# A change to a kernel

A Trainium2 kernel in Tile. Each change is traced through the code before it is run; then its result is given, and at the end why.

## The inputs

From the reference program:

~~~python
kernel_name = 'mk_adaln_d1_jaxref_r4_9c84b6'
~~~

The reference program's inputs, by name, type and shape:

~~~text
L0_attn_X: float32 [4, 512, 512]
L0_attn_W_in: float32 [1536, 512]
L0_attn_b_in: float32 [1536]
L0_attn_W_out: float32 [512, 512]
L0_attn_b_out: float32 [512]
L0_ffn_gate_w: float32 [64, 512]
L0_ffn_gu_w: float32 [64, 256, 512]
L0_ffn_dp_w: float32 [64, 512, 128]
L0_ffn_sh_gate_w: float32 [128, 512]
L0_ffn_sh_up_w: float32 [128, 512]
L0_ffn_sh_down_w: float32 [512, 128]
L0_ffn_sh_gate1_w: float32 [1, 512]
L0_c: float32 [4, 512]
L0_wmod: float32 [512, 3072]
~~~

## The kernel

This version passes the check below. Parts that the changes do not touch are left out, as marked.

~~~python
from contextlib import ExitStack
import concourse.bass as bass
from concourse import mybir
from concourse.masks import make_identity
from concourse._compat import with_exitstack
F32 = mybir.dt.float32
FR = mybir.dt.float32r
F16 = mybir.dt.float16
BF = mybir.dt.bfloat16
I32 = mybir.dt.int32
U32 = mybir.dt.uint32
AF = mybir.ActivationFunctionType
ALU = mybir.AluOpType
AX = mybir.AxisListType
PSUM = bass.MemoryType.PSUM
DRAM = bass.MemoryType.DRAM
P = 128
D = 512
KC = 4
NT = 2048
NB = 4
NE = 64
ROW = 528
CAPS = [384] * 4 + [336] * 4 + [304] * 8 + [288] * 8 + [272] * 8 + [256] * 32
@with_exitstack
def adaln_block_kernel(ctx, tc, A, out, caps=CAPS, dbg=None):
    nc = tc.nc
    V, S, G, T = nc.vector, nc.scalar, nc.gpsimd, nc.tensor
    dma = nc.sync.dma_start
    dram = ctx.enter_context(tc.tile_pool(name="dram", bufs=1, space=DRAM))
    keep = ctx.enter_context(tc.tile_pool(name="keep", bufs=1))
# ... lines 32 to 40 stand in the diff
    V.memset(ones, 1.0)
    mhalf = keep.tile([P, 2], F32, name="mhalf")
    V.memset(mhalf, -0.5)
    iota_e = keep.tile([P, NE], F32, name="iota_e")
    iota_r = keep.tile([P, P], F16, name="iota_r")
    iota_p = keep.tile([P, 1], F32, name="iota_p")
    lo_code = keep.tile([P, P, 8], F16, name="lo_code")
    hi_code = keep.tile([P, 3, NE, 8], F16, name="hi_code")
    cnt = keep.tile([P, NE], F32, name="cnt")
    with tc.tile_pool(name="ini", bufs=1) as ini:
        it = ini.tile([P, 3, NE, 8], I32, name="it")
        G.iota(it.rearrange("p a b c -> p (a b c)")[:, :P], [[1, P]], base=0, channel_multiplier=0)
        V.tensor_copy(iota_r, it.rearrange("p a b c -> p (a b c)")[:, :P])
        V.tensor_copy(iota_e, it.rearrange("p a b c -> p (a b c)")[:, :NE])
        V.tensor_copy(lo_code, iota_r[:, :, None].broadcast_to([P, P, 8]))
        G.iota(it, [[1, 3], [-32, NE], [0, 8]], base=32 * (NE - 1), channel_multiplier=0)
        V.tensor_copy(hi_code, it)
        ip = ini.tile([P, 1], I32, name="ip")
        G.iota(ip, [[1, 1]], base=0, channel_multiplier=1)
        V.tensor_copy(iota_p, ip)
    V.tensor_scalar(cnt, iota_e, -4096.0, 4096.0 * (NE - 1), ALU.mult, ALU.add)
    upper = keep.tile([P, P], F16, name="upper")
    V.tensor_scalar(upper, iota_r, iota_p, None, ALU.is_gt)
    onesh = keep.tile([P, P], F16, name="onesh")
# ... lines 65 to 68 left out
    pad_row = keep.tile([P, 1], F32, name="pad_row")
    V.tensor_scalar(pad_row, iota_p, float(NT + 1), None, ALU.add)
    er_f = keep.tile([P, NE], F32, name="er_f")
    er_i = keep.tile([1, NE], I32, name="er_i")
    caps_f = keep.tile([P, NE], F32, name="caps_f")
    dma(caps_f, A["caps"].broadcast_to([P, NE]))
    olist = keep.tile([P, 2, NE], F32, name="olist")
    nov = keep.tile([1, 1], I32, name="nov")
    turn_f = keep.tile([P, 1], F32, name="turn_f")
    V.memset(turn_f, 0.0)
    idx = keep.tile([P, 3, NE], I32, name="idx")
# ... lines 80 to 83 left out
    def split(hi, lo, src, he, le):
        (S.copy if he is S else he.tensor_copy)(hi, src)
        le.tensor_tensor(lo, src, hi.bitcast(F32), ALU.subtract)
    def mm3(ps, pairs):
        n = len(pairs)
        for i, (lh, ll, rh, rl) in enumerate(pairs):
            T.matmul(ps, lh, rh, start=i == 0, stop=False)
            T.matmul(ps, lh, rl, start=False, stop=False)
            T.matmul(ps, ll, rh, start=False, stop=i == n - 1)
# ... lines 93 to 98 stand in the diff
        sm = c1.enter_context(tc.tile_pool(name="small", bufs=3))
        big = c1.enter_context(tc.tile_pool(name="big", bufs=5))
        front = c1.enter_context(ExitStack())
        WB = front.enter_context(tc.tile_pool(name="front1", bufs=1, side="right"))
        wk = front.enter_context(tc.tile_pool(name="front2", bufs=2, side="right"))
        def pair(nm):
            t = big.tile([P, 2, KC, 256], FR, name=nm, tag="big")
            return t[:, 0], t[:, 1]
        def staged(nm, src):
            t = big.tile([P, KC, D], F32, name=nm, tag="big")
            dma(t, src.rearrange("(k p) n -> p k n", p=P))
            return t
        def row(j, b):
            r = (WB if j < 2 else W).tile([P, D], F32, name=f"row{j}_{b}", tag=f"row{j}")
            dma(r, rows_d[j][b:b + 1].broadcast_to([P, D]))
            return r
        cT = WB.tile([P, KC, NB], F32, name="cT")
        dma(cT, A["cT"].rearrange("(k p) b -> p k b", p=P))
        cs = WB.tile([P, KC, NB], F32, name="cs")
        S.activation(cs, cT, AF.Silu)
# ... lines 119 to 124 left out
            ps = pm.tile([P, D], F32, name=f"psm{j}", tag="pm")[:NB]
# ... lines 126 to 145 left out
        ps = mod_part(0, ms[0])
        V.tensor_copy(sa_r, ps)
        ps = mod_part(1, ms[1])
# ... lines 149 to 157 left out
        def w_in(j):
            jsl = slice(j * D, (j + 1) * D)
            raw = staged(f"wi{j}", A["WinT"][:, jsl])
# ... lines 161 to 184 left out
        def w_out():
            raw = staged("wo", A["WoutT"])
            for k in range(KC):
                split(OH[:, k], OL[:, k], raw[:, k], S, V)
            raw = wk.tile([P, KC, 65], F32, name="graw", tag="hf")
            dma(raw, A["gT"].rearrange("(k p) n -> p k n", p=P))
            split(gH, gL, raw, S, V)
        accT = pq.tile([P, 3, NE], F32, name="accT", tag="pq")
        def rope(t, cst, nm):
            a = wk.tile([P, 2, P], F32, name="ra" + nm, tag="ra")
            tv = t[:, :256].rearrange("p (a d) -> p a d", a=2)
            G.tensor_tensor(a, tv, cst[:, 0:1].broadcast_to([P, 2, P]), ALU.mult)
            s = wk.tile([P, 2, P], F32, name="rs" + nm, tag="rs")
            G.tensor_tensor(s[:, 0], tv[:, 1], cst[:, 1], ALU.mult)
            G.tensor_tensor(s[:, 1], tv[:, 0], cst[:, 2], ALU.mult)
            G.tensor_tensor(tv, a, s, ALU.add)
        hs, rg, kvs, qs, ac, h2s, th, rl, pos, sel = {}, {}, {}, {}, {}, {}, {}, {}, {}, {}
        def h_prep(b, u):
            mv = sm.tile([P, 2, 2], F32, name=f"mv{b}{u}", tag="mv")
            xs = []
            for i in range(2):
                t = b * 4 + u * 2 + i
                if t not in x_pre:
                    load_x(t)
                x = x_pre[t]
                bs = sm.tile([P, 6], F32, name=f"bs{t}", tag="bs")
                V.bn_stats(bs, x)
                V.bn_aggr(mv[:, i], bs)
                xs.append(x)
            ve = sm.tile([P, 2], F32, name=f"ve{b}{u}", tag="ve")
            V.tensor_scalar(ve, mv[:, :, 1], 1e-5, None, ALU.add)
            rs = sm.tile([P, 2], F32, name=f"rstd{b}{u}", tag="rstd")
            G.tensor_tensor(rs, ve, mhalf[:, :2], ALU.pow)
            hH, hL = hs[b, u] = pair(f"h{b}{u}")
# ... lines 219 to 225 stand in the diff
                ps = pt.tile([P, 2, 256], F32, name=f"psh{b}{u}{kk}", tag="pt")
                hf = wk.tile([P, 2, 256], F32, name=f"hf{b}{u}{kk}", tag="hf")
                for q in range(2):
                    k = kk * 2 + q
                    for i in range(2):
                        T.transpose(ps[:, q, i * P:(i + 1) * P], ns[i][:, k * P:(k + 1) * P], ident)
                    S.activation(hf[:, q], ps[:, q], AF.Identity, scale=col[:, 1, k, b:b + 1], bias=col[:, 0, k, b:b + 1])
                split(hH[:, kk * 2:kk * 2 + 2], hL[:, kk * 2:kk * 2 + 2], hf, S, V)
            if (b, u) != (0, 0):
                residual(b, u, xs, ns)
            return b, u, xs, ns
        def residual(b, u, xs, ns):
            if b not in rg:
                rg[b] = row(0, b), row(1, b)
            rg1, rg0 = rg[b]
            for i in range(2):
                t = b * 4 + u * 2 + i
                q1 = wk.tile([P, D], F32, name=f"q1{t}", tag="q1")
                G.tensor_tensor(q1, xs[i], rg0, ALU.add)
                G.tensor_tensor(ns[i], ns[i], rg1, ALU.mult)
                G.tensor_tensor(q1, q1, ns[i], ALU.add)
                dma(base_d[t * P:(t + 1) * P], q1)
        def proj(b, i, j):
            ps = pq.tile([P, D], F32, name=f"ps{j}{b}{i}", tag="pq")
            hH, hL = hs[b, i // 2]
            tsl = slice(i % 2 * P, i % 2 * P + P)
# ... lines 252 to 259 stand in the diff
            rope(kt, cst, f"k{b}{i}")
            vt = wk.tile([P, D], F32, name=f"vt{b}{i}", tag="vt")
            V.tensor_tensor(vt, proj(b, i, 2), b_in[:, 2 * D:], ALU.add)
            sq = wk.tile([P, D], BF, name=f"sq{b}{i}", tag="sq", bufs=1)
            ss = sm.tile([P, 1], F32, name=f"ss{b}{i}", tag="ss")
            S.activation(sq, kt, AF.Square, accum_out=ss)
            sc = sm.tile([P, 1], F32, name=f"sc{b}{i}", tag="sc")
            V.tensor_scalar(sc, ss, 1e-24, None, ALU.max)
# ... lines 268 to 290 stand in the diff
                    k = kk * 2 + q
                    for i in range(2):
# ... lines 293 to 298 stand in the diff
            for i in range(2):
                t = t0 + i
                tsl = slice(i * P, (i + 1) * P)
                ps = pq.tile([P, D], F32, name=f"pso{t}", tag="pq")
                mm3(ps, [(yH[:, k, tsl], yL[:, k, tsl], OH[:, k], OL[:, k]) for k in range(KC)])
                base = tk.tile([P, D], F32, name=f"base{t}", tag="base")
                dma(base, base_d[t * P:(t + 1) * P])
                h2 = h2s[t] = tk.tile([P, ROW], F32, name=f"h2{t}", tag="h2", bufs=4)
                x1 = h2[:, :D]
                V.tensor_tensor(x1, ps, rga, ALU.mult)
                V.tensor_tensor(x1, x1, base, ALU.add)
                dma(x1_d[t * P:(t + 1) * P], x1)
                bs = sm.tile([P, 6], F32, name=f"bt{t}", tag="bs")
                V.bn_stats(bs, x1)
                m2 = sm.tile([P, 2], F32, name=f"m2{t}", tag="m2")
                V.bn_aggr(m2, bs)
                v2 = sm.tile([P, 1], F32, name=f"v2{t}", tag="v2")
                V.tensor_scalar(v2, m2[:, 1:2], 1e-5, None, ALU.add)
                r2 = sm.tile([P, 1], F32, name=f"r2{t}", tag="r2")
                G.tensor_tensor(r2, v2, mhalf[:, :1], ALU.pow)
                mr = sm.tile([P, 1], F32, name=f"mr{t}", tag="mr")
                V.scalar_tensor_tensor(mr, m2[:, 0:1], -1.0, r2, ALU.mult, ALU.mult)
                S.activation(x1, x1, AF.Identity, scale=r2, bias=mr)
                G.tensor_tensor(x1, x1, rcb, ALU.mult)
                G.tensor_tensor(x1, x1, rsb, ALU.add)
        def route(b, u):
# ... lines 325 to 337 stand in the diff
            S.copy(lt, psl[:65])
            pl = pm.tile([P, 2, 65], F32, name=f"pl{nm}", tag="pm")
            for i in range(2):
                T.transpose(pl[:, i], lt[:, i * P:(i + 1) * P], ident[:65, :65])
            lg = sm.tile([P, 2, 65], F32, name=f"lg{nm}", tag="lg", bufs=2)
            S.copy(lg, pl)
            bsl = slice(t0, t0 + 2)
            m8 = sm.tile([P, 2, 8], F32, name=f"m8{nm}", tag="m8")
            i8 = sm.tile([P, 2, 8], U32, name=f"i8{nm}", tag="i8")
            sl = sel[b, u] = sm.tile([P, 2, NE], F16, name=f"sel{nm}", tag="sel", bufs=4)
            for i in range(2):
                V.max(m8[:, i], lg[:, i, :NE])
                V.max_index(i8[:, i], m8[:, i], lg[:, i, :NE])
                mp = sm.tile([P, NE], F32, name=f"mp{nm}{i}", tag="mp", bufs=2)
                V.match_replace(mp, m8[:, i], lg[:, i, :NE], -3.0e38)
                V.tensor_tensor(sl[:, i], mp, lg[:, i, :NE], ALU.not_equal)
            V.tensor_copy(eid_all[:, bsl], i8)
            ex = sm.tile([P, 2, 8], F32, name=f"ex{nm}", tag="ex")
            V.tensor_tensor(ex, m8, m8[:, :, 0:1].broadcast_to([P, 2, 8]), ALU.subtract)
            S.activation(ex, ex, AF.Exp)
            es = sm.tile([P, 2], F32, name=f"es{nm}", tag="es")
            V.tensor_reduce(es, ex, AX.X, ALU.add)
            V.reciprocal(es, es)
            V.tensor_tensor(w_all[:, bsl], ex, es[:, :, None].broadcast_to([P, 2, 8]), ALU.mult)
            for t in (t0, t0 + 1):
                S.copy(h2s[t][:, D:D + 8], eid_all[:, t])
                S.copy(h2s[t][:, D + 8:D + 16], w_all[:, t])
                dma(table[t * P:(t + 1) * P], h2s[t])
            sg = sm.tile([P, 2], F32, name=f"sgt{nm}", tag="sgt")
# ... lines 367 to 372 stand in the diff
                T.matmul(pp[:, 0], upper, sl[:, i], start=True, stop=True)
                T.matmul(pp[:, 1], onesh, sl[:, i], start=True, stop=True)
                V.tensor_tensor(ps_[:, i], pp[:, 0], cnt, ALU.add)
                V.tensor_tensor(cnt, pp[:, 1], cnt, ALU.add)
        def place(b, u):
            t0 = b * 4 + u * 2
            nm = f"{b}{u}"
            k8 = sm.tile([P, 2, 8], F32, name=f"k8{nm}", tag="k8")
            for i in range(2):
                ky = sm.tile([P, NE], F32, name=f"ky{nm}{i}", tag="mp", bufs=2)
                V.tensor_tensor(ky, pos[b, u][:, i], sel[b, u][:, i], ALU.mult)
                V.max(k8[:, i], ky)
            ka = key_all[:, t0:t0 + 2]
            V.tensor_copy(ka, k8)
            ki = sm.tile([P, 2, 2, 8], I32, name=f"ki{nm}", tag="ki")
            V.tensor_scalar(ki[:, 0], ka, 127, None, ALU.bitwise_and)
            V.tensor_scalar(ki[:, 1], ka, 7, None, ALU.logical_shift_right)
            kh = sm.tile([P, 2, 2, 8], F16, name=f"kh{nm}", tag="kh")
            V.tensor_copy(kh, ki)
            for i in range(2):
                t = t0 + i
                tok = sm.tile([P, 1], F32, name=f"tok{t}", tag="tok")
                V.tensor_scalar(tok, iota_p, float(t * P + 1), None, ALU.add)
                ol = sm.tile([P, P, 8], F16, name=f"ol{t}", tag="ol", bufs=1)
                V.tensor_tensor(ol, lo_code, kh[:, 0, i, None].broadcast_to([P, P, 8]), ALU.is_equal)
                S.activation(ol, ol, AF.Copy, scale=tok)
                oh = sm.tile([P, 3 * NE, 8], F16, name=f"oh{t}", tag="oh", bufs=1)
                V.tensor_tensor(oh, hi_code.rearrange("p a b c -> p (a b) c"), kh[:, 1, i, None].broadcast_to([P, 3 * NE, 8]), ALU.is_equal)
                for k in range(8):
                    T.matmul(accT.rearrange("p a b -> p (a b)"), ol[:, :, k], oh[:, :, k], start=t == 0 and k == 0, stop=t == 15 and k == 7)
        w_in(1)
# ... lines 404 to 522 stand in the diff
            def __init__(self, nm, cap, par):
# ... lines 524 to 535 stand in the diff
                        T.transpose(ps[:, k, :R], g[j][:R, k * P:(k + 1) * P], ident[:R, :R])
                    split(self.hH[:, :, j * P:j * P + R], self.hL[:, :, j * P:j * P + R], ps[:, :, :R], S, V)
                self.weigh()
            def up(self):
                nm, cap, (wH, wL) = self.nm, self.cap, self.w
                one = pq.tile([P, 2, 256], F32, name=f"pg{nm}", tag="pq") if cap <= 256 else None
                pgs = []
                for q in range(2):
                    ps = pq.tile([P, D], F32, name=f"pg{nm}{q}", tag="pq") if one is None else one[:, q]
# ... lines 545 to 551 stand in the diff
            def down(self):
                wH, wL = self.w
                iH, iL = inH[self.par], inL[self.par]
# ... lines 555 to 624 stand in the diff
        n = nc.values_load(nov[:1, :1], min_val=0, max_val=NE)
        with tc.For_i(0, n, 1):
            here = op.tile([P, NE], F32, name="here")
            V.tensor_scalar(here, iota_e, turn_f, None, ALU.is_equal)
            pick = op.tile([P, 2], F32, name="pick")
            jk = op.tile([P, NE], F32, name="ojk")
            for j in range(2):
                V.scalar_tensor_tensor(jk, here, 1.0, olist[:, j], ALU.mult, ALU.mult, accum_out=pick[:, j:j + 1])
            V.tensor_scalar(turn_f, turn_f, 1.0, None, ALU.add)
# ... lines 634 to 636 left out
            raw = op.tile([P, 1536], F32, name="oraw")
            dma(raw, A["wp"][bass.ds(e, 1)].rearrange("o p n -> (o p) n"))
            wH = op.tile([P, 1536], FR, name="owH")
            wL = op.tile([P, 1536], FR, name="owL")
            split(wH, wL, raw, S, V)
            for u in range(8):
                hH = o2.tile([P, KC, 256], FR, name=f"ohH{u}", tag="ohH")
                hL = o2.tile([P, KC, 256], FR, name=f"ohL{u}", tag="ohL")
# ... lines 645 to 648 left out
                    ps = pt.tile([P, KC, P], F32, name=f"ope{t}", tag="pt")
# ... lines 650 to 658 left out
                sil = o2.tile([P, 256], F32, name=f"osil{u}", tag="osil")
                S.activation(sil, pgs[0], AF.Silu)
                V.tensor_tensor(sil, sil, pgs[1], ALU.mult)
                iH = o2.tile([P, 256], FR, name=f"oiH{u}", tag="oiH")
                iL = o2.tile([P, 256], FR, name=f"oiL{u}", tag="oiL")
                split(iH, iL, sil, S, V)
                for j in range(2):
# ... lines 666 to 668 left out
                    V.scalar_tensor_tensor(past, eid_all[:, t], pick[:, 0:1], w_all[:, t], ALU.is_equal, ALU.mult, accum_out=wo[:, 0:1])
# ... lines 670 to 672 left out
                    kf = o2.tile([P, 2, 8], F32, name=f"okf{t}", tag="okf")
                    V.tensor_copy(kf, ki)
                    V.tensor_scalar(kf[:, 1], kf[:, 1], -1.0, float(NE - 1), ALU.mult, ALU.add)
                    V.tensor_scalar(kf[:, 0], kf[:, 0], pick[:, 1:2], None, ALU.is_ge)
                    V.scalar_tensor_tensor(past, kf[:, 1], pick[:, 0:1], kf[:, 0], ALU.is_equal, ALU.mult, accum_out=wo[:, 1:2])
                    V.tensor_tensor(wo[:, 0:1], wo[:, 0:1], wo[:, 1:2], ALU.mult)
                    ps = pm.tile([P, D], F32, name=f"opd{t}", tag="pm")
# ... lines 680 to 686 stand in the diff
            gb = fp.tile([P, D], F32, name=f"gbf{b}", tag="gb", bufs=2)
            dma(gb, rows_d[5][b:b + 1].broadcast_to([P, D]))
# ... lines 689 to 700 stand in the diff
def _lay_out(x, caps=CAPS):
    import numpy as np
    f = np.float32
    perm = np.concatenate([np.arange(0, 256, 2), np.arange(1, 256, 2), np.arange(256, 512)])
    perm3 = np.concatenate([perm, perm + 512, perm + 1024])
    inv = (f(1.0) / f(10000.0) ** (np.arange(0, 256, 2, dtype=f) / f(256))).astype(f)
    ang = np.arange(512, dtype=f)[:, None] * inv[None, :]
# ... lines 708 to 710 left out
    a = {
        "X": x["L0_attn_X"].reshape(2048, 512),
        "WinT": x["L0_attn_W_in"][perm3].T,
        "b_in": x["L0_attn_b_in"][perm3][None],
        "WoutT": x["L0_attn_W_out"].T[perm],
        "b_out": x["L0_attn_b_out"][None],
        "gT": np.concatenate([x["L0_ffn_gate_w"], x["L0_ffn_sh_gate1_w"]]).T,
        "ws": np.concatenate([np.concatenate([x["L0_ffn_sh_gate_w"], x["L0_ffn_sh_up_w"]]).T.reshape(4, 128, 256)
                              .transpose(1, 0, 2).reshape(128, 1024), x["L0_ffn_sh_down_w"].T], axis=1),
# ... lines 720 to 726 left out
def kernel(**inputs):
# ... lines 728 to 733 left out
    A = {k: nc.dram_tensor(k, v.shape, mybir.dt.from_np(v.dtype), kind="ExternalInput").ap() for k, v in arrays.items()}
# ... lines 735 to 739 left out
~~~

## The check

Each version is built for the chip and then run in the instruction-level simulator with its race detector on. The run must end, and the outputs must be finite and agree with the reference within bounds. A version can fail by a data race, a semaphore race, a deadlock, NaN or inf, wrong values, a read of memory that it has not written, or a refusal by the build. The simulator fills memory that was never written with NaN and refuses most reads of bytes that still belong to an earlier tile. Tile gives a tile its slot at its first write; tiles of one tag take their slots in the order in which the code first writes them, while other ready work may be reordered; a deadlock over slots is found when the kernel is built. The race detector takes semaphore waits and drains, with what follows from them, as order. Queue order serves between TensorE's matmuls and transposes, except in the row-tile case below; on another engine it does not order a compute instruction's write after an earlier compute instruction's read, whatever the distance. It also counts as data races, when nothing orders them, two engines on one PSUM bank and 32-partition quadrant, reads included; two matmuls from different row tiles of one tiling mode into one bank and quadrant; and two Pool instructions in which different Q7 cores both read or both write the same 16 partitions, the cores being counted from each operand's start partition. A wait on an engine's compute instruction covers its earlier compute instructions. Most reads of SBUF or PSUM bytes last written under another tensor's name are refused, padding included.

## Change 1, to the kernel above

~~~diff
--- before.py
+++ after.py
@@ -32,9 +32,8 @@
     rows_d = [dram.tile([NB, D], F32, name=f"rows{j}") for j in range(6)]
     base_d = dram.tile([NT, D], F32, name="base_d")
     x1_d = dram.tile([NT, D], F32, name="x1_d")
-    xs_d = dram.tile([NT, D], F32, name="xs_d")
     table = dram.tile([NT + P, ROW], F32, name="table")
-    acc = [dram.tile([NT + P, D], F32, name=f"acc{j}") for j in range(2)]
+    acc = dram.tile([NT + P, D], F32, name="acc")
     ident = keep.tile([P, P], F32, name="ident")
     make_identity(nc, ident)
     ones = keep.tile([P, 1], F32, name="ones")
@@ -93,6 +92,8 @@
     pq = ctx.enter_context(tc.tile_pool(name="pq", bufs=4, space=PSUM))
     pt = ctx.enter_context(tc.tile_pool(name="pt", bufs=2, space=PSUM))
     pm = ctx.enter_context(tc.tile_pool(name="pm", bufs=2, space=PSUM))
+    ctx.enter_context(tc.manual_schedule(engines={mybir.EngineType.PE}))
+    later = ctx.enter_context(ExitStack())
     with ExitStack() as c1:
         W = c1.enter_context(tc.tile_pool(name="weights", bufs=1))
         tk = c1.enter_context(tc.tile_pool(name="tail", bufs=2))
@@ -219,7 +220,7 @@
             ns = []
             for i in range(2):
                 t = b * 4 + u * 2 + i
-                n = wk.tile([P, D], F32, name=f"n{t}", tag="n")
+                n = tk.tile([P, D], F32, name=f"n{t}", tag="base") if t < 2 else wk.tile([P, D], F32, name=f"n{t}", tag="n")
                 V.tensor_scalar(n, xs[i], mv[:, i, 0:1], rs[:, i:i + 1], ALU.subtract, ALU.mult)
                 ns.append(n)
             for kk in range(2):
@@ -252,8 +253,9 @@
             jsl = slice(j * D, (j + 1) * D)
             mm3(ps, [(hH[:, k, tsl], hL[:, k, tsl], WH[:, k, jsl], WL[:, k, jsl]) for k in range(KC)])
             return ps
-        def qkv(b, i):
-            cst = wk.tile([P, 3, P], F32, name=f"cst{b}{i}", tag="cst")
+        csts = {}
+        def kv(b, i):
+            cst = csts[b, i] = wk.tile([P, 3, P], F32, name=f"cst{b}{i}", tag="cst")
             dma(cst, A["rot"][i * P:(i + 1) * P])
             kt = wk.tile([P, D], F32, name=f"kt{b}{i}", tag="kt")
             V.tensor_tensor(kt, proj(b, i, 1), b_in[:, D:2 * D], ALU.add)
@@ -268,23 +270,25 @@
             rn = sm.tile([P, 1], F32, name=f"rn{b}{i}", tag="rn")
             G.tensor_tensor(rn, sc, mhalf[:, :1], ALU.pow)
             if i == 0:
-                kvs[b] = wk.tile([P, D], F32, name=f"kvs{b}", tag="kvs", bufs=1)
+                kvs[b] = tk.tile([P, D], F32, name=f"kvs{b}", tag="kvs", bufs=1)
             V.scalar_tensor_tensor(vt if i else kvs[b], kt, rn, vt, ALU.mult, ALU.mult)
             if i:
                 G.tensor_tensor(kvs[b], kvs[b], vt, ALU.add)
+        def q(b, i):
             qt = qs[b, i] = tk.tile([P, D], F32, name=f"qt{b}{i}", tag="qt", bufs=4)
             V.tensor_tensor(qt, proj(b, i, 0), b_in[:, :D], ALU.add)
-            rope(qt, cst, f"q{b}{i}")
-            if i == 3:
+            rope(qt, csts[b, i], f"q{b}{i}")
+        def total(b):
+            if True:
                 psa = pm.tile([P, KC], F32, name=f"psa{b}", tag="pm")
                 for k in range(KC):
                     T.matmul(psa[:, k:k + 1], kvs[b][:, k * P:(k + 1) * P], ones, start=True, stop=True)
                 ac[b] = sm.tile([P, KC], F32, name=f"ac{b}", tag="ac")
                 V.tensor_copy(ac[b], psa)
-        def out_proj(b, u):
-            t0 = b * 4 + u * 2
+        ys = {}
+        def yt(b, u):
             nm = f"{b}{u}"
-            yH, yL = pair(f"y{nm}")
+            yH, yL = ys[b, u] = pair(f"y{nm}")
             for kk in range(2):
                 ps = pt.tile([P, 2, 256], F32, name=f"psy{nm}{kk}", tag="pt")
                 for q in range(2):
@@ -293,6 +297,9 @@
                         T.transpose(ps[:, q, i * P:(i + 1) * P], qs[b, u * 2 + i][:, k * P:(k + 1) * P], ident)
                     S.activation(yH[:, k], ps[:, q], AF.Copy, scale=ac[b][:, k:k + 1])
                     V.scalar_tensor_tensor(yL[:, k], ps[:, q], ac[b][:, k:k + 1], yH[:, k].bitcast(F32), ALU.mult, ALU.subtract)
+        def yo(b, u):
+            t0 = b * 4 + u * 2
+            yH, yL = ys[b, u]
             if u == 0:
                 rl[b] = row(2, b), row(3, b), row(4, b)
             rga, rcb, rsb = rl[b]
@@ -325,13 +332,12 @@
             t0 = b * 4 + u * 2
             nm = f"{b}{u}"
             tH, tL = pair(f"t{nm}")
-            for kk in range(2):
-                ps = pt.tile([P, 2, 256], F32, name=f"pst{nm}{kk}", tag="pt")
-                for q in range(2):
-                    k = kk * 2 + q
-                    for i in range(2):
-                        T.transpose(ps[:, q, i * P:(i + 1) * P], h2s[t0 + i][:, k * P:(k + 1) * P], ident)
-                split(tH[:, kk * 2:kk * 2 + 2], tL[:, kk * 2:kk * 2 + 2], ps, S, V)
+            for i in range(2):
+                ps = pt.tile([P, KC, P], F32, name=f"pst{nm}{i}", tag="pt")
+                for k in range(KC):
+                    T.transpose(ps[:, k], h2s[t0 + i][:, k * P:(k + 1) * P], ident)
+                isl = slice(i * P, (i + 1) * P)
+                split(tH[:, :, isl], tL[:, :, isl], ps, S, V)
             psl = pm.tile([P, 256], F32, name=f"psl{nm}", tag="pm")
             mm3(psl[:65], [(gH[:, k], gL[:, k], tH[:, k], tL[:, k]) for k in range(KC)])
             lt = tk.tile([65, 256], F32, name=f"lt{nm}", tag="lt", bufs=1)
@@ -367,6 +373,9 @@
             S.activation(sg, lg[:, :, 64], AF.Exp, scale=-1.0)
             V.tensor_scalar(sg, sg, 1.0, None, ALU.add)
             V.reciprocal(sg_all[:, bsl], sg)
+        def count(b, u):
+            nm = f"{b}{u}"
+            sl = sel[b, u]
             ps_ = pos[b, u] = sm.tile([P, 2, NE], F32, name=f"pos{nm}", tag="pos", bufs=4)
             for i in range(2):
                 pp = pm.tile([P, 2, NE], F32, name=f"pp{nm}{i}", tag="pm")
@@ -404,119 +413,68 @@
         w_in(2)
         dma(b_in, A["b_in"].broadcast_to([P, 3 * D]))
         late = h_prep(0, 0)
+        kv(0, 0)
+        kv(0, 1)
         w_in(0)
         scratch_rows()
         residual(*late)
-        qkv(0, 0)
-        qkv(0, 1)
         h_prep(0, 1)
+        q(0, 0)
+        q(0, 1)
+        kv(0, 2)
+        q(0, 2)
         w_out()
-        qkv(0, 2)
+        h_prep(1, 0)
+        kv(0, 3)
+        q(0, 3)
         late_rows()
-        h_prep(1, 0)
-        qkv(0, 3)
         h_prep(1, 1)
         zt = tk.tile([P, ROW], F32, name="zt", tag="h2", bufs=4)
-        tc.keep_in_program_order(V.memset(zt, 0.0))
+        V.memset(zt, 0.0)
         dma(table[NT:], zt)
-        for a in acc:
-            dma(a.rearrange("(a p) d -> p a d", p=P), zt[:, None, :D].broadcast_to([P, 17, D]))
-        for b in range(NB):
+        dma(acc[NT:], zt[:, :D])
+        for b in range(NB - 1):
             n = b + 1
-            more = n < NB
-            if more:
-                qkv(n, 0)
-            out_proj(b, 0)
-            if more:
-                qkv(n, 1)
-                if n + 1 < NB:
-                    h_prep(n + 1, 0)
+            kv(n, 0)
+            total(b)
+            yt(b, 0)
+            q(n, 0)
+            yo(b, 0)
+            if b:
+                place(b - 1, 0)
+            kv(n, 1)
+            yt(b, 1)
+            q(n, 1)
+            yo(b, 1)
             if b:
                 place(b - 1, 1)
             route(b, 0)
-            out_proj(b, 1)
-            if more:
-                qkv(n, 2)
+            if n + 1 < NB:
+                h_prep(n + 1, 0)
+            kv(n, 2)
+            count(b, 0)
+            q(n, 2)
             route(b, 1)
-            if more:
-                qkv(n, 3)
-                if n + 1 < NB:
-                    h_prep(n + 1, 1)
-            place(b, 0)
-        place(NB - 1, 1)
-        key = sm.tile([P, NE], F32, name="key", tag="mp", bufs=2)
-        V.scalar_tensor_tensor(cnt, iota_e, 4096.0, cnt, ALU.mult, ALU.add)
-        V.tensor_scalar(cnt, cnt, 4096.0 * (NE - 1), None, ALU.subtract)
-        V.scalar_tensor_tensor(key, cnt, 64.0, iota_e, ALU.mult, ALU.subtract)
-        mine = sm.tile([P, NE], F32, name="mine", tag="mp", bufs=2)
-        V.tensor_scalar(mine, iota_e, pe, None, ALU.is_equal)
-        kc = sm.tile([P, 1], F32, name="kc", tag="f1")
-        V.scalar_tensor_tensor(mine, mine, 1.0, key, ALU.mult, ALU.mult, accum_out=kc)
-        rank = sm.tile([P, 1], F32, name="rank", tag="f2")
-        V.tensor_scalar(mine, key, kc, None, ALU.is_gt, ALU.add, accum_out=rank)
-        perm = sm.tile([P, NE], F16, name="perm", tag="fo", bufs=3)
-        V.tensor_scalar(perm, iota_r[:, :NE], rank, None, ALU.is_equal)
-        peb = sm.tile([P, P], F16, name="peb", tag="fl", bufs=3)
-        V.tensor_scalar(peb, onesh, pe, None, ALU.mult)
-        pse = pm.tile([P, NE], F32, name="pse", tag="pm")
-        T.matmul(pse, peb[:NE], perm[:NE], start=True, stop=True)
-        V.tensor_copy(er_f, pse)
-        V.tensor_copy(er_i, pse[:1])
-        cape = sm.tile([P, NE], F32, name="cape", tag="mp", bufs=2)
-        cap1 = sm.tile([P, 1], F32, name="cap1", tag="f1")
-        V.scalar_tensor_tensor(cape, perm, 1.0, caps_f, ALU.mult, ALU.mult, accum_out=cap1)
-        V.tensor_scalar(cape, key, kc, None, ALU.is_equal)
-        nk = sm.tile([P, 1], F32, name="nk", tag="f2")
-        V.scalar_tensor_tensor(cape, cape, 1.0, cnt, ALU.mult, ALU.mult, accum_out=nk)
-        ov = sm.tile([P, 1], F16, name="ov", tag="tok")
-        V.tensor_tensor(ov, nk, cap1, ALU.is_gt)
-        pso = pm.tile([P, 2], F32, name="pso", tag="pm")
-        T.matmul(pso[:, 0:1], upper[:NE], ov[:NE], start=True, stop=True)
-        T.matmul(pso[:, 1:2], onesh[:NE], ov[:NE], start=True, stop=True)
-        V.tensor_copy(nov, pso[:1, 1:2])
-        orank = sm.tile([P, 1], F32, name="orank", tag="f3")
-        V.tensor_copy(orank, pso[:, 0:1])
-        operm = sm.tile([P, NE], F16, name="operm", tag="fo", bufs=3)
-        V.tensor_scalar(operm, iota_r[:, :NE], orank, None, ALU.is_equal)
-        V.tensor_tensor(operm, operm, ov.broadcast_to([P, NE]), ALU.mult)
-        capb = sm.tile([P, P], F16, name="capb", tag="fl", bufs=3)
-        V.tensor_scalar(capb, onesh, cap1, None, ALU.mult)
-        psv = pm.tile([P, 2, NE], F32, name="psv", tag="pm")
-        T.matmul(psv[:, 0], peb[:NE], operm[:NE], start=True, stop=True)
-        T.matmul(psv[:, 1], capb[:NE], operm[:NE], start=True, stop=True)
-        V.tensor_copy(olist, psv)
-        ident_h = sm.tile([P, P], F16, name="ident_h", tag="fl", bufs=3)
-        V.tensor_copy(ident_h, ident)
-        th = sm.tile([P, 192], F16, name="th", tag="fo", bufs=3)
-        V.tensor_copy(th, accT.rearrange("p a b -> p (a b)"))
-        tT = sm.tile([NE, 3, P], F16, name="tT", tag="fz", bufs=1)
-        pst = pt.tile([NE, 3, P], F16, name="pst", tag="pt")
-        for j in range(3):
-            T.transpose(pst[:, j], th[:, j * NE:(j + 1) * NE], ident_h)
-        V.tensor_copy(tT, pst)
-        psi = pm.tile([P, 3, NE], F32, name="psi", tag="pm")
-        for j in range(3):
-            T.matmul(psi[:, j], tT[:, j], perm[:NE], start=True, stop=True)
-        zi = sm.tile([P, 3, NE], F32, name="zi", tag="fz", bufs=1)
-        V.tensor_scalar(zi, psi, 0.0, pad_row, ALU.is_equal, ALU.mult)
-        V.scalar_tensor_tensor(idx, psi, -1.0, zi, ALU.add, ALU.add)
-    with ExitStack() as c2:
-        wp = c2.enter_context(tc.tile_pool(name="ew", bufs=2))
-        ep = c2.enter_context(tc.tile_pool(name="ep", bufs=2))
-        fix = c2.enter_context(tc.tile_pool(name="fix", bufs=1))
-        inH = [fix.tile([P, 384], FR, name=f"inH{j}") for j in range(2)]
-        inL = [fix.tile([P, 384], FR, name=f"inL{j}") for j in range(2)]
-        zf = fix.tile([P, 384], F32, name="zf")
+            if n + 1 < NB:
+                h_prep(n + 1, 1)
+            kv(n, 3)
+            count(b, 1)
+            q(n, 3)
+        front.close()
+        cp = later.enter_context(tc.tile_pool(name="units", bufs=2, side="right", reuse_waits="tile"))
+        pools = {}
+        inH = [cp.tile([P, 384], FR, name=f"inH{j}", tag=f"inH{j}", bufs=1) for j in range(2)]
+        inL = [cp.tile([P, 384], FR, name=f"inL{j}", tag=f"inL{j}", bufs=1) for j in range(2)]
+        zf = cp.tile([P, 384], F32, name="zf", tag="sil")
         V.memset(zf, 0.0)
         for j in range(2):
             V.tensor_copy(inH[j], zf)
             V.tensor_copy(inL[j], zf)
-        c2.enter_context(tc.manual_schedule(engines={mybir.EngineType.SP, mybir.EngineType.PE}))
-        def weights(src, nm):
-            raw = wp.tile([P, 1536], F32, name=f"raw{nm}", tag="raw")
+        def weights(pool, bufs, src, nm):
+            raw = pool.tile([P, 1536], F32, name=f"raw{nm}", tag="raw", bufs=bufs)
             dma(raw, src)
-            wH = wp.tile([P, 1536], FR, name=f"wH{nm}", tag="wH", bufs=3)
-            wL = wp.tile([P, 1536], FR, name=f"wL{nm}", tag="wL", bufs=3)
+            wH = pool.tile([P, 1536], FR, name=f"wH{nm}", tag="wH", bufs=bufs)
+            wL = pool.tile([P, 1536], FR, name=f"wL{nm}", tag="wL", bufs=bufs)
             split(wH, wL, raw, S, V)
             return wH, wL
         class Unit:
@@ -524,12 +482,13 @@
                 self.nm, self.cap, self.par = nm, cap, par
                 self.rows = [min(P, cap - j * P) for j in range((cap + P - 1) // P)]
             def load(self):
-                self.g = [ep.tile([P, ROW], F32, name=f"g{self.nm}{j}", tag="g", bufs=8) for j in range(len(self.rows))]
+                self.g = [(pools["w"] if self.r % 2 else cp).tile([P, ROW], F32, name=f"g{self.nm}{j}", tag="g", bufs=6)
+                          for j in range(len(self.rows))]
                 self.fetch()
             def turn(self):
                 nm, g = self.nm, self.g
-                self.hH = ep.tile([P, KC, 384], FR, name=f"ehH{nm}", tag="hH", bufs=3)
-                self.hL = ep.tile([P, KC, 384], FR, name=f"ehL{nm}", tag="hL", bufs=3)
+                self.hH = cp.tile([P, KC, 384], FR, name=f"ehH{nm}", tag="hH", bufs=3)
+                self.hL = cp.tile([P, KC, 384], FR, name=f"ehL{nm}", tag="hL", bufs=3)
                 for j, R in enumerate(self.rows):
                     ps = pt.tile([P, KC, P], F32, name=f"pe{nm}{j}", tag="pt")
                     for k in range(KC):
@@ -545,7 +504,7 @@
                     mm3(ps[:, :cap], [(wH[:, k * 256 + q * P:k * 256 + q * P + P], wL[:, k * 256 + q * P:k * 256 + q * P + P],
                                        self.hH[:, k, :cap], self.hL[:, k, :cap]) for k in range(KC)])
                     pgs.append(ps)
-                sil = ep.tile([P, 384], F32, name=f"esil{nm}", tag="sil")
+                sil = cp.tile([P, 384], F32, name=f"esil{nm}", tag="sil")
                 S.activation(sil[:, :cap], pgs[0][:, :cap], AF.Silu)
                 V.tensor_tensor(sil[:, :cap], sil[:, :cap], pgs[1][:, :cap], ALU.mult)
                 split(inH[self.par][:, :cap], inL[self.par][:, :cap], sil[:, :cap], S, V)
@@ -555,70 +514,172 @@
                 for j, R in enumerate(self.rows):
                     ps = pm.tile([P, D], F32, name=f"pd{self.nm}{j}", tag="pm")
                     mm3(ps, [(iH[:, j * P:j * P + P], iL[:, j * P:j * P + P], wH[:, 1024:], wL[:, 1024:])])
-                    o = ep.tile([P, D], F32, name=f"eo{self.nm}{j}", tag="eo", bufs=4)
+                    o = cp.tile([P, D], F32, name=f"eo{self.nm}{j}", tag="eo", bufs=4)
                     S.activation(o[:R], ps[:R], AF.Copy, scale=self.ws(j))
                     self.store(j, o)
         class Shared(Unit):
             def __init__(self, u):
                 super().__init__(f"s{u}", 256, u % 2)
+                self.r = 0
                 self.u = u
             def fetch(self):
                 for j in range(2):
                     t = self.u * 2 + j
                     dma(self.g[j][:, :D], table[t * P:(t + 1) * P, :D])
                 if self.u == 0:
-                    Shared.w = weights(A["ws"], "s")
-                if self.u % 2 == 0:
-                    Shared.gb = ep.tile([P, D], F32, name=f"gb{self.u}", tag="gb")
-                    dma(Shared.gb, rows_d[5][self.u // 2:self.u // 2 + 1].broadcast_to([P, D]))
-                self.row = Shared.gb
+                    Shared.w = weights(cp, 1, A["ws"], "s")
             def weigh(self):
                 pass
             def ws(self, j):
                 return sg_all[:, self.u * 2 + j:self.u * 2 + j + 1]
             def store(self, j, o):
                 t = self.u * 2 + j
-                x1 = ep.tile([P, D], F32, name=f"sx{t}", tag="sx")
-                dma(x1, x1_d[t * P:(t + 1) * P])
-                G.tensor_tensor(o, o, self.row, ALU.mult)
-                G.tensor_tensor(x1, x1, o, ALU.add)
-                dma(xs_d[t * P:(t + 1) * P], x1)
+                dma(acc[t * P:(t + 1) * P], o)
         class Routed(Unit):
-            tick = 0
             def __init__(self, r):
                 super().__init__(f"r{r}", caps[r], r % 2)
                 self.r = r
+                self.stores = []
             def rows_of(self, j):
                 return bass.IndirectOffsetOnAxis(ap=idx[:self.rows[j], j, self.r:self.r + 1], axis=0)
             def fetch(self):
                 e = nc.sync.value_load(er_i[:1, self.r:self.r + 1], min_val=0, max_val=NE - 1)
-                self.w = weights(A["wp"][bass.ds(e, 1)].rearrange("o p n -> (o p) n"), self.nm)
+                self.w = weights(pools["w"], 3, A["wp"][bass.ds(e, 1)].rearrange("o p n -> (o p) n"), self.nm)
                 for j, R in enumerate(self.rows):
                     G.indirect_dma_start(out=self.g[j][:R], out_offset=None, in_=table, in_offset=self.rows_of(j),
                                          bounds_check=NT + P - 1, oob_is_err=True)
             def weigh(self):
-                self.wt = ep.tile([P, 3], F32, name=f"ws{self.r}", tag="ws", bufs=4)
+                self.wt = cp.tile([P, 3], F32, name=f"ws{self.r}", tag="ws", bufs=4)
                 for j, R in enumerate(self.rows):
-                    jk = ep.tile([P, 8], F32, name=f"jk{self.r}{j}", tag="jk")
+                    jk = cp.tile([P, 8], F32, name=f"jk{self.r}{j}", tag="jk")
                     V.scalar_tensor_tensor(jk[:R], self.g[j][:R, D:D + 8], er_f[:R, self.r:self.r + 1],
                                            self.g[j][:R, D + 8:D + 16], ALU.is_equal, ALU.mult, accum_out=self.wt[:R, j:j + 1])
             def ws(self, j):
                 return self.wt[:self.rows[j], j:j + 1]
             def store(self, j, o):
-                G.indirect_dma_start(out=acc[Routed.tick], out_offset=self.rows_of(j), in_=o[:self.rows[j]], in_offset=None,
+                ins = G.indirect_dma_start(out=acc, out_offset=self.rows_of(j), in_=o[:self.rows[j]], in_offset=None,
                                      bounds_check=NT + P - 1, oob_is_err=True, compute_op=ALU.add)
-                Routed.tick ^= 1
+                for other in self.stores:
+                    tc.declare_no_dep(ins.ins, other, reason="one expert, disjoint rows")
+                self.stores.append(ins.ins)
         units = [Shared(u) for u in range(8)] + [Routed(r) for r in range(NE)]
+        def up(i):
+            units[i].up()
+        def turn(i):
+            units[i].load()
+            units[i].turn()
+        def down(i):
+            units[i].down()
+        b = NB - 1
+        turn(0)
+        total(b)
+        turn(1)
+        yt(b, 0)
+        up(0)
+        yo(b, 0)
+        place(b - 1, 0)
+        yt(b, 1)
+        turn(2)
+        up(1)
+        yo(b, 1)
+        down(0)
+        place(b - 1, 1)
+        route(b, 0)
+        turn(3)
+        up(2)
+        down(1)
+        count(b, 0)
+        route(b, 1)
+        turn(4)
+        up(3)
+        down(2)
+        count(b, 1)
+        key = sm.tile([P, NE], F32, name="key", tag="key", bufs=1)
+        V.scalar_tensor_tensor(cnt, iota_e, 4096.0, cnt, ALU.mult, ALU.add)
+        V.tensor_scalar(cnt, cnt, 4096.0 * (NE - 1), None, ALU.subtract)
+        V.scalar_tensor_tensor(key, cnt, 64.0, iota_e, ALU.mult, ALU.subtract)
+        mine = sm.tile([P, NE], F32, name="mine", tag="mp", bufs=2)
+        V.tensor_scalar(mine, iota_e, pe, None, ALU.is_equal)
+        kc = sm.tile([P, 1], F32, name="kc", tag="kc")
+        V.scalar_tensor_tensor(mine, mine, 1.0, key, ALU.mult, ALU.mult, accum_out=kc)
+        rank = sm.tile([P, 1], F32, name="rank", tag="f2")
+        V.tensor_scalar(mine, key, kc, None, ALU.is_gt, ALU.add, accum_out=rank)
+        perm = sm.tile([P, NE], F16, name="perm", tag="perm", bufs=1)
+        V.tensor_scalar(perm, iota_r[:, :NE], rank, None, ALU.is_equal)
+        peb = sm.tile([P, P], F16, name="peb", tag="peb", bufs=1)
+        V.tensor_scalar(peb, onesh, pe, None, ALU.mult)
+        pse = pm.tile([P, NE], F32, name="pse", tag="pm")
+        T.matmul(pse, peb[:NE], perm[:NE], start=True, stop=True)
+        V.tensor_copy(er_f, pse)
+        V.tensor_copy(er_i, pse[:1])
+        place(b, 0)
+        turn(5)
+        up(4)
+        down(3)
+        place(b, 1)
+        up(5)
+        down(4)
+        ident_h = sm.tile([P, P], F16, name="ident_h", tag="fl", bufs=2)
+        V.tensor_copy(ident_h, ident)
+        th = sm.tile([P, 192], F16, name="th", tag="fo", bufs=1)
+        V.tensor_copy(th, accT.rearrange("p a b -> p (a b)"))
+        tT = sm.tile([NE, 3, P], F16, name="tT", tag="fz", bufs=1)
+        pst = pt.tile([NE, 3, P], F16, name="pst", tag="pt")
+        for j in range(3):
+            T.transpose(pst[:, j], th[:, j * NE:(j + 1) * NE], ident_h)
+        V.tensor_copy(tT, pst)
+        turn(6)
+        psi = pm.tile([P, 3, NE], F32, name="psi", tag="pm")
+        for j in range(3):
+            T.matmul(psi[:, j], tT[:, j], perm[:NE], start=True, stop=True)
+        zi = sm.tile([P, 3, NE], F32, name="zi", tag="fz", bufs=1)
+        V.tensor_scalar(zi, psi, 0.0, pad_row, ALU.is_equal, ALU.mult)
+        V.scalar_tensor_tensor(idx, psi, -1.0, zi, ALU.add, ALU.add)
+        down(5)
+        cape = sm.tile([P, NE], F32, name="cape", tag="mp", bufs=2)
+        cap1 = sm.tile([P, 1], F32, name="cap1", tag="f1")
+        V.scalar_tensor_tensor(cape, perm, 1.0, caps_f, ALU.mult, ALU.mult, accum_out=cap1)
+        V.tensor_scalar(cape, key, kc, None, ALU.is_equal)
+        nk = sm.tile([P, 1], F32, name="nk", tag="f2")
+        V.scalar_tensor_tensor(cape, cape, 1.0, cnt, ALU.mult, ALU.mult, accum_out=nk)
+        ov = sm.tile([P, 1], F16, name="ov", tag="tok")
+        V.tensor_tensor(ov, nk, cap1, ALU.is_gt)
+        pso = pm.tile([P, 2], F32, name="pso", tag="pm")
+        T.matmul(pso[:, 0:1], upper[:NE], ov[:NE], start=True, stop=True)
+        T.matmul(pso[:, 1:2], onesh[:NE], ov[:NE], start=True, stop=True)
+        V.tensor_copy(nov, pso[:1, 1:2])
+        orank = sm.tile([P, 1], F32, name="orank", tag="f3")
+        V.tensor_copy(orank, pso[:, 0:1])
+        operm = sm.tile([P, NE], F16, name="operm", tag="fo", bufs=1)
+        V.tensor_scalar(operm, iota_r[:, :NE], orank, None, ALU.is_equal)
+        V.tensor_tensor(operm, operm, ov.broadcast_to([P, NE]), ALU.mult)
+        capb = sm.tile([P, P], F16, name="capb", tag="fl", bufs=2)
+        V.tensor_scalar(capb, onesh, cap1, None, ALU.mult)
+        psv = pm.tile([P, 2, NE], F32, name="psv", tag="pm")
+        T.matmul(psv[:, 0], peb[:NE], operm[:NE], start=True, stop=True)
+        T.matmul(psv[:, 1], capb[:NE], operm[:NE], start=True, stop=True)
+        V.tensor_copy(olist, psv)
+        turn(7)
+        up(6)
+        down(6)
+    with ExitStack() as c2:
+        pools["w"] = c2.enter_context(tc.tile_pool(name="experts", bufs=3, reuse_waits="tile"))
+        c2.enter_context(tc.manual_schedule(engines={mybir.EngineType.SP}))
         n = len(units)
-        for i in range(-3, n + 1):
-            if 0 <= i + 3 < n:
+        for i in range(8, 10):
+            units[i].load()
+        for i in range(7, n + 1):
+            if i + 3 < n:
                 units[i + 3].load()
-            if 0 <= i < n:
+            if i < n:
                 units[i].up()
-            if 0 <= i + 2 < n:
+            if i == 7:
+                units[8].turn()
+            if i + 2 < n:
                 units[i + 2].turn()
-            if 0 <= i - 1 < n:
+            if i > 7:
                 units[i - 1].down()
+    later.close()
     with ExitStack() as c4:
         op = c4.enter_context(tc.tile_pool(name="ov", bufs=1))
         o2 = c4.enter_context(tc.tile_pool(name="ov2", bufs=2))
@@ -680,7 +741,7 @@
                     mm3(ps, [(iH[:, j * P:(j + 1) * P], iL[:, j * P:(j + 1) * P], wH[:, 1024:], wL[:, 1024:])])
                     o = o2.tile([P, D], F32, name=f"oo{t}", tag="oo")
                     S.activation(o, ps, AF.Copy, scale=wo[:, 0:1])
-                    G.dma_start(acc[0][t * P:(t + 1) * P], o, accum_op=ALU.add)
+                    G.dma_start(acc[t * P:(t + 1) * P], o, accum_op=ALU.add)
     with ExitStack() as c3:
         fp = c3.enter_context(tc.tile_pool(name="fin", bufs=4))
         for b in range(NB):
@@ -689,12 +750,9 @@
             for i in range(4):
                 sl = slice((b * 4 + i) * P, (b * 4 + i + 1) * P)
                 a0 = fp.tile([P, D], F32, name=f"a0{b}{i}", tag="a0")
-                dma(a0, acc[0][sl])
-                a1 = fp.tile([P, D], F32, name=f"a1{b}{i}", tag="a1")
-                dma(a1, acc[1][sl])
+                dma(a0, acc[sl])
                 x1 = fp.tile([P, D], F32, name=f"xf{b}{i}", tag="xf")
-                dma(x1, xs_d[sl])
-                V.tensor_tensor(a0, a0, a1, ALU.add)
+                dma(x1, x1_d[sl])
                 V.tensor_tensor(a0, a0, gb, ALU.mult)
                 V.tensor_tensor(a0, a0, x1, ALU.add)
                 nc.scalar.dma_start(out[sl], a0)
~~~

### Trace

1. Hunks in order.
- DRAM: `xs_d` goes, and the two `acc` tensors become one.
- `manual_schedule` on PE now opens before `c1`; a `later` stack is added.
- `n` for t<2 moves to `tk`, tag "base".
- `qkv` splits into `kv`, `q`, `total`; `cst` is kept in `csts`; `kvs` moves to `tk`.
- `out_proj` splits into `yt` and `yo`.
- `route` transposes per token tile into `[P, KC, P]`.
- `count` splits off `route`.
- New call order; `zt` zeroes only `acc[NT:]`; `front.close()`; pool `cp` ("units") on the right side.
- `g`, `hH`, `hL`, `sil`, `eo`, `wt`, `jk` move to `cp` or `pools["w"]`.
- `Shared.store` writes `acc` plainly; `Routed.store` scatter-adds with `declare_no_dep`.
- The last batch is interleaved with Shared units 0 to 7, and the ranking code is retagged.
- The routed loop starts at 7; the overflow loop and the final stage use the single `acc` and `x1_d`.

2. Values. Before, the output was (a0+a1)*gb + x1 + shared*gb. After, it is (shared + routed)*gb + x1, which is equal. `acc` rows 0 to 2047 are written by `down(0)` to `down(7)`, and rows from `NT` by `zt`. The first routed scatter comes from `units[8].down()` at i=9, after `units[7].down()` at i=8, with its dependency kept.

3. Tag "cst" (`wk`, 2 slots). The order is kv00, kv01, q00, q01, kv02, q02, kv03, q03. The third tile follows q00, the last reader of the first. Inside the loop each `q(n,i)` precedes `kv(n,i+1)`. The rotation closes.

4. Tag "base" (`tk`, 2 slots). `n0` and `n1` take both slots and are last read in `residual(*late)`. The first `base` tile comes in `yo(0,0)`, much later.

5. Tag "kvs" (1 slot) under PE program order. `kv(n,0)` writes `kvs[n]` before `total(b)` reads `kvs[b]` on PE. Is there a cycle?
- The `V.scalar_tensor_tensor` into `kvs[n]` waits for the `total(b)` matmuls.
- Those stand on PE after `proj(n,0,1)` and `proj(n,0,2)`.
- The projections need "pq" slots, which earlier Vector adds free, and those adds do not need `kvs[n]`.
- The `total(b)` matmuls need `kvs[b]`, finished by the Pool add of `kv(b,3)`, plus a "pm" slot.

The Vector engine is not in the manual schedule, so its other ready work can pass the waiting write. PE reaches `total(b)` without `kvs[n]`.

6. Tag "qt" (4 slots). In trip b=0 the tiles of batch 0 hold all four.
- `yt(0,0)` reads q00 and q01; `q(1,0)` then takes one slot.
- `yt(0,1)` frees q02 and q03 before `q(1,1)`.

The readers stand before the new projections on PE in every trip.

7. Tag "big" (5 slots), trip b=0.
- Live at entry: h10 and h11.
- y00 is freed after `yo(0,0)`; y01 follows; h10 is freed after `q(1,1)`.
- t00, h20, t01 and h21 follow, and t00 is freed inside `route`.

At most four activation pairs are live. The readers of the `staged` tiles in `mod_part` and `late_rows` are left out.

8. Tag "h2" (4 slots). `zt` is freed by its two DMAs. `yo(b,0)` and `yo(b,1)` make four tiles, and the fourth of batch 0 takes the slot of `zt`. Batch b+1's tiles follow `route(b,0)` and `route(b,1)`, whose transposes stand earlier on PE.

9. Tags "sel" and "pos" (4 slots). `sel[1,0]` is written in `route(1,0)` after `place(0,0)` and `place(0,1)`, so at most two plus two are live. `count` runs in token order, so `cnt` accumulates as before. `place` runs in order (0,0), (0,1) up to (3,1), so `start` falls on t=0 and `stop` on t=15. `accT` holds one "pq" slot, leaving three; `up` with cap 256 takes one.

10. Small tags in the tail.
- `key`, `kc`, `perm` and `peb` get tags of their own, so they survive `place`.
- "fo" (1 slot): `th` is read by the `pst` transposes before `operm` is written.
- "fl" (2 slots): `ident_h`, `capb`.
- "fz": `tT` is read by the `psi` matmuls, and `zi` is written from `psi` afterwards.
- `cnt` is rewritten after `count(3,1)`, and `place` reads `pos`, not `cnt`.

11. Shared inputs and `self.w`. `turn(u)` reads `table` rows of tiles 2u and 2u+1. `turn(6)` and `turn(7)` need `route(3,0)` and `route(3,1)`, both earlier. `Shared.w` is a class attribute set in `turn(0)`, before `up(0)`. `inH[par]` for `up(2)` follows `down(0)`, and `up(6)` follows `down(4)`. In the tail `up(5)` precedes `down(4)` with the other parity.

12. "hH" (3 slots). `turn(6)`, `turn(7)`, `up(6)`; then at i=7 come `up(7)`, `turn(8)`, `turn(9)`, and at i=8 `up(8)`, `turn(10)`. At most three are live, each freed by an earlier `up` on PE.

13. "wH" (3 slots, SP in program order).
- Loads 8, 9 and 10 fill the slots.
- Load 11 at i=8 needs the slot of unit 8, freed by `down(8)` at i=9.
- On PE, `down(8)` follows `up(9)` and `turn(11)`.
- `turn(11)` needs `g` of unit 11, gathered by Pool, not the weights.

The raw DMA of unit 11 needs only the split of unit 8, and the split of 11 can be deferred on Scalar and Vector. The old loop had the same offsets; the trace itself shows no cycle. "g" has 6 slots per parity of r, so two units of three tiles each, and unit i is turned before unit i+4 of that parity needs a third set.

14. Space. Per partition `cp` holds `hH`/`hL` 36 KiB, shared weights 18, `g` about 12.4, `eo` 8, `inH`/`inL` 6, `sil` 3, about 84 KiB. It replaces `WB` and `wk`, whose tiles are partly left out, so the total cannot be formed. In `c2`, `experts` adds 54 + 12.4 KiB after `c1` closes, which is well inside the limit.

15. The scatters freed by `declare_no_dep`. Both are accumulating DMAs into `acc` with no wait between them. Are the rows disjoint?
- Token rows are distinct within one expert.
- For empty slots `idx` = 0 − 1 + `pad_row` = `NT` + p, which depends on the partition only and not on j.
- Expert r=0 has 384 slots in three chunks. With 384 slots, an expert with fewer than 256 tokens has empty slots in chunks j=1 and j=2 at the same partitions.
- The mean load is 2048·8/64 = 256, so low-ranked experts have fewer. With caps 272 to 384, any count below 256 puts pads in chunks 1 and 2. Chunk 2 covers partitions below cap−256, and chunk 1 is empty there only if the count is below about 128 + p.
- For cap 256, both chunks pad at partition p only if the count is at most p, below 128.
- For cap 384, an overlap needs a count below 256, unlikely for the top ranks. For cap 272 it needs a count below 144.

The wide spread of `CAPS` suggests uneven loads, so a smallest expert below 128 tokens is possible but not shown. The Trainium skill, DMA: Bandwidth & Descriptors, says an accumulating DMA beside another access to the same bytes loses writes unless a semaphore wait separates them. An overlap on a pad row would be such a race.

16. Weighing. No slot cycle, unwritten read or value error follows from the printed lines. The riskiest new access is the unordered pair of scatters. The `idx` line keeps them disjoint unless one expert's count falls low enough to pad two chunks at one partition, which depends on the data. Space in step 14 is the second open point. The forecast is a pass, with a data race on a pad row the most likely alternative.

Verdict before the run: it passes the check (chance of passing: 50 in 100).

### Result

The version failed with a data race.

~~~text
RaceCondition: Single-core race (core 0)
READ(acc_69) without proper synchronization with prior op WRITE(acc_69) that updates DMASW5_49 to 640, but this READ only waited on DMASW5_49 >= 624. Both are SDMA packets (numbered per (queue, engine) ring, over the whole run, in the order their producers registered them): prior is packet #317 on SWDGE queue 0 (qPoolDynamic) engine 0; current is packet #318 on SWDGE queue 0 (qPoolDynamic) engine 0: same ring (engine 0), but no packet from #317 up to (not including) #318 carries DMB, and a bit on the later packet itself orders nothing before it. Remedy: DMB on the earlier packet (or one betwee [cut]
Prior Instruction I-10683 :  PL DMACopy wait:S[Activation_49]>=785 out=[dt.float32@acc_69_set:[[512, 2176], [1, 512]]] in=[dt.float32@eor621_10679_set:[[512, 128], [1, 512]], dt.int32@idx_117_set+126:[[192, 128], [1, 1]], R[Pool_val_2175_10681]] queue=qPoolDynamic mode=Copy oob_is_err=True cce_op=AluOpType.add single_packet=False ant_dge_precooked=False  update:S[DMASW5_49]+=16
Current Instruction I-10701 :  PL DMACopy wait:S[Activation_49]>=787 out=[dt.float32@acc_69_set:[[512, 2176], [1, 512]]] in=[dt.float32@eor631_10697_set:[[512, 128], [1, 512]], dt.int32@idx_117_set+127:[[192, 128], [1, 1]], R[Pool_val_2175_10699]] queue=qPoolDynamic mode=Copy oob_is_err=True cce_op=AluOpType.add single_packet=False ant_dge_precooked=False  update:S[DMASW6_49]+=16
  Fil
~~~

## Trying a fix

The message pairs two experts. The prior write is `eor621`, expert 62, chunk 1, `idx` offset 126, raising DMASW5 to 640; the current read is `eor631`, expert 63, chunk 1, offset 127, covered only to 624. Packets 317 and 318 are adjacent and share a ring, which does not order that read after that write. The activation counts 785 and 787 leave 786 for `eor630`, so chunk 1 of expert 63 was likely issued before chunk 0. Chunk 1 probably reached expert 62 only through chunk 0, and `tc.declare_no_dep(ins.ins, other, ...)` removed that link. Disjoint rows within one expert say nothing about earlier experts. A repair must supply completion order across experts; dropping the declaration does so and also closes step 15's pad rows. The message is cut at its remedy and end.

~~~diff
--- before.py
+++ after.py
@@ -540,5 +540,4 @@
                 super().__init__(f"r{r}", caps[r], r % 2)
                 self.r = r
-                self.stores = []
             def rows_of(self, j):
                 return bass.IndirectOffsetOnAxis(ap=idx[:self.rows[j], j, self.r:self.r + 1], axis=0)
@@ -558,9 +557,6 @@
                 return self.wt[:self.rows[j], j:j + 1]
             def store(self, j, o):
-                ins = G.indirect_dma_start(out=acc, out_offset=self.rows_of(j), in_=o[:self.rows[j]], in_offset=None,
+                G.indirect_dma_start(out=acc, out_offset=self.rows_of(j), in_=o[:self.rows[j]], in_offset=None,
                                      bounds_check=NT + P - 1, oob_is_err=True, compute_op=ALU.add)
-                for other in self.stores:
-                    tc.declare_no_dep(ins.ins, other, reason="one expert, disjoint rows")
-                self.stores.append(ins.ins)
         units = [Shared(u) for u in range(8)] + [Routed(r) for r in range(NE)]
         def up(i):
~~~

Every scatter-add into `acc` again waits for the one before it, so chunk 1 of expert 63 reaches expert 62 through chunk 0. The single `acc` and the new interleaving stay. The four `eo` slots are released by stores in program order, so the longer chain closes no cycle, and no space is added. The failing run had reached the last expert; only the overflow loop and final stage could still hide a fault, and their accesses to `acc` keep ordinary dependencies. Chance of passing: 88 in 100.

The patched version passed the check.

The run confirms that restoring the edges clears the reported race; the patched version was not run on a chip. That chunk 0 went out late is inferred from counts. The patch adds more order than needed: it gives up the overlap of chunks with disjoint rows within one expert, but keeps the single `acc`. The printed code shows no second `declare_no_dep`. The forecast's "only the overflow loop and final stage could still hide a fault" leaves out chunk 0 of expert 63.

## Why change 1 failed

The rule that decides the case is in the message and in the Trainium skill, DMA: Bandwidth & Descriptors: one ring does not order a later DMA's read after an earlier DMA's write, and an accumulate beside another write of the same bytes can lose data. Before the change every dependency between scatters into one `acc` tensor was kept, so no chunk could pass its predecessors in that tensor.

Experts share tokens, so a chip could lose a real contribution (not run). A lost add on a pad row `NT` + p never reaches the output.

The trace in hindsight. Step 15 reached the right line but asked too narrow a question, whether the chunks of one expert are disjoint; its answer "Token rows are distinct within one expert" is true. It never asked what else the cut edge ordered. `store` shows no other ordering between chunk 1 and the previous expert, and Pool is not under `manual_schedule`. Each token goes to eight experts (`V.max(m8[:, i], ...)`), and pad rows `NT` + p repeat across experts, so overlap between neighbours was visible in the code.

Step 2's "with its dependency kept" is about the first routed scatter, chunk 0 of expert 0; the step did not go on to chunks 1 and 2, whose edges to the chunks before them were cut. Step 16's claim that the `idx` line keeps the scatters disjoint holds only within an expert.

The pad-row counts of step 15 (256, 144, 128) recount correctly. The failing run did not report that overlap, and in the patched version the chunks of one expert are ordered again, so it is no longer a race.

To carry over. When `declare_no_dep` removes an edge between accumulating DMAs into one DRAM tensor, list what the freed DMA was ordered after only through that edge (earlier groups of writers), and what later readers relied on it. Then check that a completion wait, direct or through other waits, replaces each such order wherever the two accesses can touch the same bytes.
